# Cross-attention, gated linear attention and a top-2 mixture of experts

A Trainium2 kernel in raw Bass, and a series of changes to it. Each change is traced through the code, then its result is given.

The kernel updates the 16 tiles of 128 rows in three phases: a cross-attention, a gated linear attention, and a feed-forward layer that sends each row to two of eight experts. PE runs the products, ACT and DVE empty PSUM and do the functions and elementwise work, the sync engine loads weights, and gpsimd splits weights, gathers and scatters. In the linear attention, step `r` interleaves the front of round `r` with the back of round `r - 1`, over eight rounds of two tiles. SBUF is placed by hand: a low region is reused by each phase, and a late region lies inside the expert-weight area `w13`, so a `load_expert` has to wait for any tensors under it. All order between engines comes from counted semaphores.

## The inputs

The reference program's inputs, by name, type and shape:

~~~text
x: float32 [64, 32, 256]
ctx_1024: float32 [64, 257, 256]
L0_xattn_Wk: float32 [256, 256]
L0_xattn_Wv: float32 [256, 256]
L0_xattn_bv: float32 [256]
L0_xattn_Wq: float32 [256, 256]
L0_xattn_bq: float32 [256]
L0_xattn_Wo: float32 [256, 256]
L0_xattn_bo: float32 [256]
L0_attn_w_qkv: float32 [256, 3072]
L0_attn_w_gate: float32 [256, 1024]
L0_attn_w_out: float32 [1024, 256]
L0_ffn_gate_w: float32 [8, 256]
L0_ffn_w1: float32 [8, 1024, 256]
L0_ffn_w2: float32 [8, 256, 1024]
L0_ffn_w3: float32 [8, 1024, 256]
~~~

## The kernel

This version passes the check below. Parts that the changes do not touch are left out, as marked.

~~~python
from contextlib import ExitStack
import numpy as np
import concourse.bass as bass
from concourse import mybir
F32 = mybir.dt.float32
F32R = mybir.dt.float32r
I32 = mybir.dt.int32
U32 = mybir.dt.uint32
ALU = mybir.AluOpType
ACT = mybir.ActivationFunctionType
AX = mybir.AxisListType
P = 128
B, T, D = 64, 32, 256
S = 257
DC = D // P
BT = P // T
NT = B // BT
KC = S // P
H, HD = 16, 64
HF = H * HD
FC = HF // P
E, HID = 8, 1024
HC = HID // P
TOP = 2
SLOT_TILES = (TOP * NT * P + E * (P - 1)) // P
SLOTS = SLOT_TILES * P
MAXT = NT
LN_EPS = 1e-5
DEN_EPS = 1e-6
C_ID = 0
C_MASK = C_ID + P
C_TWOS = C_MASK + T
C_LOW = C_TWOS + P
C_ONES = C_LOW + P
C_BATCH = C_ONES + P
C_IOTA = C_BATCH + BT
C_STEP = C_IOTA + E
C_TILE = C_STEP + MAXT
# ... lines 39 to 42 left out
C_END = C_EPS2 + 1
def constants():
# ... lines 45 to 50 left out
    c[:, C_ONES:C_ONES + P] = 1.0
    c[:, C_BATCH:C_BATCH + BT] = p[:, None] // T == np.arange(BT)[None, :]
    c[:, C_IOTA:C_IOTA + E] = np.arange(E)
    c[:, C_STEP:C_STEP + MAXT] = P * np.arange(MAXT)
# ... lines 55 to 59 left out
    return c
def wait(eng, sem, value):
    if isinstance(value, int) and value <= 0:
        return
    eng.wait_ge(sem, value)
def skewed(eng, step, first, lo, hi, last):
    for t in range(first, lo):
        step(t, t % 2)
    with eng.Fori(0, (hi - lo) // 2) as i:
        for u in range(2):
            step(lo + 2 * i + u, (lo + u) % 2)
    for t in range(hi, last):
        step(t, t % 2)
def valid(t, n):
    return not isinstance(t, int) or 0 <= t < n
def program(nc, a, out):
    with ExitStack() as ctx:
        build(nc, ctx, a, out)
def build(nc, ctx, a, out):
    BASE = 16512
    TOP_ADDR = 229344
    EXP_BYTES = 2 * DC * HID * 4
    W13_AT = TOP_ADDR - E * EXP_BYTES
    EARLY = 2
    LATE_AT = W13_AT + EARLY * EXP_BYTES
    slab = ctx.enter_context(nc.sbuf_tensor("slab", [P, (TOP_ADDR - BASE) // 4], F32))
    at = {"low": BASE, "late": LATE_AT}
    def place(name, shape, dtype=F32, where="low"):
        n = 4
        for d in shape[1:]:
            n *= d
        t = nc.alloc_sbuf_tensor_at(name, shape, dtype, offset=at[where])
        at[where] += (n + 31) // 32 * 32
        return t
    con = place("con", [P, C_END])
    bn6 = [place(f"bn6_{i}", [P, NT, 6]) for i in range(3)]
    mean = [place(f"mean{i}", [P, NT]) for i in range(3)]
    rstd = [place(f"rstd{i}", [P, NT]) for i in range(3)]
    half = place("half", [P, NT])
    sq = place("sq", [P, NT])
    eps = place("eps", [P, 1])
    tile_e = place("tile_e", [P, SLOT_TILES], I32)
    slot_row = place("slot_row", [P, SLOT_TILES], I32)
    slot_w = place("slot_w", [P, SLOT_TILES])
    experts_at = at["low"]
    x_all = place("x_all", [P, NT, D])
    gw = place("gw", [P, DC, E])
    w_out = place("w_out", [P, FC, D])
    shared = at["low"]
    w13 = nc.alloc_sbuf_tensor_at("w13", [P, E, 2, DC, HID], F32, offset=W13_AT)
    ident = con[:, C_ID:C_ID + P]
    ones = con[:, C_ONES:C_ONES + P]
    wa_hi = nc.alloc_sbuf_tensor_at("wa_hi", [P, DC, 4 * HF], F32R, offset=TOP_ADDR - 2 * DC * 4 * HF * 4)
    wa_lo = nc.alloc_sbuf_tensor_at("wa_lo", [P, DC, 4 * HF], F32R, offset=TOP_ADDR - DC * 4 * HF * 4)
    SW = 512
    NPIECE = DC * 4 * HF // SW
    assert NPIECE == NT
    wq = place("wq", [P, DC, D], where="late")
    wk = place("wk", [P, DC, D], where="late")
    wv = place("wv", [P, DC, D], where="late")
    wo = place("wo", [P, DC, D], where="late")
    stage = place("stage", [P, 2, SW], where="late")
    ctx_n = place("ctx_n", [P, 2, BT, KC, D], where="late")
    ctx_t = place("ctx_t", [P, 2, BT, DC, S])
    ctx_l = place("ctx_l", [BT, 2, D])
    bqc = place("bqc", [P, DC])
    bvc = place("bvc", [P, DC])
# ... lines 127 to 134 left out
    qkT = place("qkT", [P, 2, DC, P])
    mx = place("mx", [P, 2, 1])
    nmx = place("nmx", [P, 2, 1])
    rs = place("rs", [P, 2, 1])
    rrs = place("rrs", [P, 2, 1])
    prob = place("prob", [P, 2, S + 3])
    p_last = place("p_last", [P, 2, BT])
    pT = place("pT", [P, 2, KC, P])
    pTl = place("pTl", [BT, 2, P])
    cn = place("cn", [P, D])
    cT = place("cT", [P, DC, P])
    zero = place("zero", [P, D])
    assert at["low"] <= W13_AT and at["late"] <= TOP_ADDR - 2 * DC * 4 * HF * 4, (at, W13_AT)
    at["low"], at["late"] = shared, LATE_AT
    att = place("att", [P, 2, FC, 2, T], where="late")
    den = place("den", [P, 2, FC * 2 * T], where="late")
    neg = place("neg", [P, 2, 512], where="late")
    ex = place("ex", [P, 2, 512], where="late")
    xn2 = place("xn2", [P, 2, D], where="late")
    assert at["late"] <= TOP_ADDR - 2 * DC * 4 * HF * 4
    qT = place("qT", [P, FC, 2 * P])
    kT = place("kT", [P, FC, 2 * P])
    xT_hi = place("xT_hi", [P, DC, 2 * P], F32R)
    xT_lo = place("xT_lo", [P, DC, 2 * P], F32R)
    v_sb = place("v_sb", [P, 2, HF])
    goT = place("goT", [P, 2, FC, 2 * P])
    assert at["low"] <= W13_AT, (at, W13_AT)
    PC = 1024
    at["low"] = experts_at + 10 * PC * 4
    at["late"] = LATE_AT
    xn3 = place("xn3", [P, NT, D], where="late")
    assert at["late"] <= LATE_AT + EXP_BYTES
    xT3 = place("xT3", [P, 2, DC, P])
    IN_SLOTS = 4
    sc = place("sc", [P, NT, E])
    m8 = place("m8", [P, NT, 8])
    i8 = place("i8", [P, NT, 8], U32)
    i8f = place("i8f", [P, NT, 8])
    first = place("first", [P, NT, E])
    second = place("second", [P, NT, E])
    both = place("both", [P, NT, E])
    scan = [place(f"scan{i}", [P, NT + 8, E]) for i in range(2)]
    cmp = place("cmp", [P, E, MAXT])
    tiles = [place(f"tiles{i}", [P, 4 + E]) for i in range(2)]
    slot = place("slot", [P, NT, E])
# ... lines 180 to 194 left out
    spare = place("spare", [P, SLOT_TILES])
    assert at["low"] <= W13_AT, (at, W13_AT)
    at["low"] = experts_at
    w_hi = place("w_hi", [P, 6, PC], F32R)
    w_lo = place("w_lo", [P, 6, PC], F32R)
# ... lines 200 to 206 left out
    y_sb = place("y_sb", [P, D])
    assert at["low"] <= W13_AT, (at, W13_AT)
    ps = ctx.enter_context(nc.psum_tensor("ps", [P, 8, 512], F32))
    xn_d = nc.dram_tensor("xn_d", ((NT + 1) * P, D), F32, kind="Internal").ap()
    def sem(name):
        return ctx.enter_context(nc.semaphore(name))
    l_con, l_wx, l_wo, l_z = (sem(n) for n in ("l_con", "l_wx", "l_wo", "l_z"))
    XQ = 4
    l_x = [sem(f"l_x{q}") for q in range(XQ)]
    l_stage = [sem("l_stage0"), sem("l_stage1")]
    l_ctxT = [sem("l_ctxT0"), sem("l_ctxT1")]
    l_ctxN = [sem("l_ctxN0"), sem("l_ctxN1")]
    l_w13 = sem("l_w13")
    s_st, s_var, s_part, s_sqrt, s_rstd, s_bvb, s_mm, s_ev, s_zero, s_split_hi, s_split_lo = (
        sem(n) for n in ("s_st", "s_var", "s_part", "s_sqrt", "s_rstd", "s_bvb", "s_mm", "s_ev", "s_zero", "s_split_hi", "s_split_lo"))
    (x_ln, x_tr, x_xnT, x_qk, x_qkT, x_sc, x_max, x_nmax, x_exp, x_plast, x_pt, x_pT, x_pv, x_norm, x_ct, x_cT,
     x_out, x_bias, x_x1, x_bn) = (sem("x_" + n) for n in (
         "ln", "tr", "xnT", "qk", "qkT", "sc", "max", "nmax", "exp", "plast", "pt", "pT", "pv", "norm", "ct", "cT",
         "out", "bias", "x1", "bn"))
    (a_ln, a_tr, a_hi, a_lo, a_qk, a_neg, a_e, a_qku, a_gt, a_gtu, a_v, a_vu, a_sc, a_att, a_den, a_de, a_rec, a_norm,
     a_num, a_o, a_y, a_x2, a_bn) = (sem("a_" + n) for n in (
         "ln", "tr", "hi", "lo", "qk", "neg", "e", "qk_used", "gate", "gate_used", "v", "v_used", "sc", "att", "den",
         "de", "rec", "norm", "num", "o", "y", "x2", "bn"))
    g_ln, g_tr, g_xT, g_mm, g_sc, g_max, g_idx, r_step, r_d, r_e1, r_sum, r_in, r_tab, r_map, r_done = (
        sem(n) for n in ("g_ln", "g_tr", "g_xT", "g_mm", "g_sc", "g_max", "g_idx", "r_step", "r_d", "r_e1",
                         "r_sum", "r_in", "r_tab", "r_map", "r_done"))
    g_keep = sem("g_keep")
    o_init = sem("o_init")
    (f_xs, f_xtr, f_xh, f_xl, f_up, f_dn, f_uhi, f_ulo, f_dhi, f_dlo, f_silu, f_h, f_t, f_hh, f_hl, f_y,
     f_st) = (sem("f_" + n) for n in (
         "xs", "xtr", "xh", "xl", "up", "dn", "uhi", "ulo", "dhi", "dlo", "silu", "h", "t", "hh", "hl",
         "y", "st"))
    f_w2 = [sem("f_w2a"), sem("f_w2b")]
    block = ctx.enter_context(nc.Block())
    X_LO, X_HI = 4, 12
    @block.sync
    def _(sp):
        for buf, name in ((wq, "Wq"), (wk, "Wk"), (wv, "Wv"), (wo, "WoT")):
            sp.dma_start(buf[:, :, :], a[name].rearrange("(c p) n -> p c n", p=P)).then_inc(l_wx, 16)
        for buf, name in ((bqc, "bq"), (bvc, "bv"), (bor, "bo")):
            sp.dma_start(buf[:, :], a[name]).then_inc(l_wx, 16)
        sp.dma_start(con[:, :], a["con"]).then_inc(l_con, 16)
# ... lines 249 to 251 left out
        def load(t, p):
            if not valid(t, NT):
                return
            wait(sp, x_sc, t - 1)
            sp.dma_start(ctx_t[:, p, :, :, :].rearrange("p b c s -> p (b c s)"), a["ctxT"][t, :, :]).then_inc(l_ctxT[p], 16)
            wait(sp, x_pv, t - 1)
            sp.dma_start(ctx_n[:, p, :, :, :].rearrange("p b c d -> p (b c d)"), a["ctxN"][t, :, :]).then_inc(l_ctxN[p], 16)
            sp.dma_start(ctx_l[:, p, :], a["ctxL"][t, :, :]).then_inc(l_ctxN[p], 16)
            wait(sp, s_split_lo, t - 1)
            sp.dma_start(stage[:, p, :], a["w_a"][:, bass.ds(t * SW, SW)]).then_inc(l_stage[p], 16)
        for t in range(2):
            load(t, t)
        sp.dma_start(w_out[:, :, :], a["w_out"].rearrange("(c p) n -> p c n", p=P)).then_inc(l_wo, 16)
        sp.dma_start(gw[:, :, :], a["gate"].rearrange("(c p) n -> p c n", p=P)).then_inc(l_wo, 16)
        for t in range(2, X_LO):
            load(t, t % 2)
        with sp.Fori(0, (X_HI - X_LO) // 2) as i:
            for u in range(2):
                load(X_LO + 2 * i + u, u)
        for t in range(X_HI, NT):
            load(t, t % 2)
        def load_expert(e):
            sp.dma_start(w13[:, e, :, :, :].rearrange("p w c h -> p (w c h)"), a["w13"][e, :, :]).then_inc(l_w13, 16)
        for e in range(EARLY):
            load_expert(e)
        sp.wait_ge(a_v, 4 * NT // 2)
        for e in range(E // 2, E):
            load_expert(e)
        sp.wait_ge(a_num, NT // 2)
        sp.wait_ge(a_o, BT * NT // 2)
        for e in range(EARLY + 1, E // 2):
            load_expert(e)
        sp.wait_ge(a_x2, NT // 2)
        sp.dma_start(out[0:NT * P, :].rearrange("(t p) d -> p t d", p=P), x_all[:, :, :]).then_inc(o_init, 16)
        for q in range(XQ):
            sp.wait_ge(g_ln, (q + 1) * NT // XQ)
            ts = slice(q * NT // XQ, (q + 1) * NT // XQ)
            sp.dma_start(xn_d[ts.start * P:ts.stop * P, :].rearrange("(t p) d -> p t d", p=P), xn3[:, ts, :]).then_inc(g_keep, 16)
        sp.wait_ge(g_keep, 16 * XQ)
        sp.wait_ge(g_tr, NT)
        load_expert(EARLY)
        def load_w2(t):
            e = sp.value_load(tile_e[0:1, bass.ds(t, 1)], min_val=0, max_val=E - 1)
            for c in range(2):
                wait(sp, f_dlo, 2 * (t - 1) + c + 1)
                sp.dma_start(w2_sb[:, c * HC // 2:(c + 1) * HC // 2, :].rearrange("p c d -> p (c d)"),
                             a["w2"][bass.ds(e, 1), :, c * HC // 2 * D:(c + 1) * HC // 2 * D].rearrange("e p n -> (e p) n")).then_inc(f_w2[c], 16)
        sp.wait_ge(r_done, 1)
# ... lines 300 to 304 left out
    def _(pool):
# ... lines 306 to 312 left out
        with pool.Fori(0, NT // 2) as i:
            for p in range(2):
# ... lines 315 to 321 left out
                pool.tensor_tensor(lo_all[:, bass.ds(t * SW, SW)], stage[:, p, :],
                                   hi_all[:, bass.ds(t * SW, SW)].bitcast(F32), ALU.subtract).then_inc(s_split_lo, 1)
        def gather(t):
            if not valid(t, SLOT_TILES):
                return
            wait(pool, f_xtr, t)
            pool.indirect_dma_start(xs_sb[:, :], None, xn_d, bass.IndirectOffsetOnAxis(slot_row[:, t:t + 1], 0)).then_inc(f_xs, 16)
# ... lines 329 to 332 left out
        def scatter(t):
            if not valid(t, SLOT_TILES):
                return
            pool.wait_ge(f_y, t + 1)
            wait(pool, f_st, 16 * t)
            pool.indirect_dma_start(out, bass.IndirectOffsetOnAxis(slot_row[:, t:t + 1], 0), y_sb[:, :], None,
                                    compute_op=ALU.add).then_inc(f_st, 16)
# ... lines 340 to 345 left out
    def _(pe):
        def mm3(dst, l_hi, l_lo, r_hi, r_lo, first, last):
            pe.matmul(dst, l_hi, r_hi, start=first, stop=False)
            pe.matmul(dst, l_hi, r_lo, start=False, stop=False)
            return pe.matmul(dst, l_lo, r_hi, start=False, stop=last)
# ... lines 351 to 372 left out
        def tr(t, p):
            if not valid(t, NT):
                return
            wait(pe, x_ln, t + 1)
            wait(pe, x_xnT, t)
            for dc in range(DC):
                m = pe.transpose(ps[:, 2, dc * P:(dc + 1) * P], xn[:, p, dc * P:(dc + 1) * P], ident)
            m.then_inc(x_tr, 1)
# ... lines 381 to 401 left out
        def p_tr(t, p):
            if not valid(t, NT):
                return
            wait(pe, x_plast, t + 1)
            wait(pe, x_pT, t)
            for kc in range(KC):
                pe.transpose(ps[:, 4, kc * P:(kc + 1) * P], prob[:, p, kc * P:(kc + 1) * P], ident)
            pe.transpose(ps[0:BT, 4, KC * P:(KC + 1) * P], p_last[:, p, :], ident).then_inc(x_pt, 1)
        def pv(t, p):
            if not valid(t, NT):
# ... lines 412 to 416 left out
            for kc in range(KC):
                for b in range(BT):
                    m = pe.matmul(ps[b * T:(b + 1) * T, 5, 0:D], pT[:, p, kc, b * T:(b + 1) * T], ctx_n[:, p, b, kc, :],
                                  start=False, stop=kc == KC - 1, tile_position=(0, b * T), skip_group_check=True)
            m.then_inc(x_pv, 1)
        def c_tr(t, p):
            if not valid(t, NT):
                return
            wait(pe, x_norm, t + 1)
            wait(pe, x_cT, t)
            for dc in range(DC):
                m = pe.transpose(ps[:, 6, dc * P:(dc + 1) * P], cn[:, dc * P:(dc + 1) * P], ident)
            m.then_inc(x_ct, 1)
        def proj(t, p):
            if not valid(t, NT):
                return
            wait(pe, x_cT, t + 1)
            wait(pe, x_x1, t)
            for dc in range(DC):
                m = pe.matmul(ps[:, 7, 0:D], cT[:, dc, :], w_vo[:, dc, :], start=dc == 0, stop=dc == DC - 1)
            m.then_inc(x_out, 1)
        def xstep(t, p):
            scores(t, p)
            tr(t + 2, p)
            pv(t - 1, 1 - p)
            qk(t + 1, 1 - p)
            p_tr(t, p)
            c_tr(t - 1, 1 - p)
            proj(t - 2, p)
        skewed(pe, xstep, -2, X_LO, X_HI, NT + 2)
        NR = NT // 2
        def a_trs(r):
            if not valid(r, NR):
                return
            wait(pe, a_ln, 2 * r + 2)
            wait(pe, a_o, 4 * r - 4)
            for dc in range(DC):
                for s in range(2):
                    m = pe.transpose(ps[:, 7, dc * 2 * P + s * P:dc * 2 * P + (s + 1) * P],
                                     xn2[:, s, dc * P:(dc + 1) * P], ident)
            m.then_inc(a_tr, 1)
        def across(bank, f):
            for half in range(2):
                cols = slice(f + half * P, f + (half + 1) * P)
                for dc in range(DC):
                    m = mm3(ps[:, bank, half * 2 * P:(half + 1) * 2 * P], wa_hi[:, dc, cols], wa_lo[:, dc, cols],
                            xT_hi[:, dc, :], xT_lo[:, dc, :], dc == 0, dc == DC - 1)
            return m
        def a_qks(r, ns):
            for n in ns:
                if n < 4:
                    wait(pe, a_vu, 4 * (r - 1) + n + 1)
                else:
                    wait(pe, a_qku, 8 * r + n - 3)
                across(n % 4, (n % 2) * HF + (n // 2) * 2 * P).then_inc(a_qk, 1)
        def a_gates(r):
            for n in range(4):
                wait(pe, a_qku, 8 * r + n + 5)
                across(n, 3 * HF + n * 2 * P).then_inc(a_gt, 1)
        def a_values(r):
            for n in range(4):
                s, j = n // 2, n % 2
                wait(pe, a_gtu, 4 * r + n + 1)
                f = 2 * HF + j * 512
                for dc in range(DC):
                    m = mm3(ps[:, n, :], xT_hi[:, dc, s * P:(s + 1) * P], xT_lo[:, dc, s * P:(s + 1) * P],
                            wa_hi[:, dc, f:f + 512], wa_lo[:, dc, f:f + 512], dc == 0, dc == DC - 1)
                m.then_inc(a_v, 1)
        def a_scores(r):
            wait(pe, a_qku, 8 * r + 8)
            wait(pe, a_o, 4 * r)
            for s in range(2):
                for c in range(FC):
                    for b in range(BT):
                        tok = slice(s * P + b * T, s * P + (b + 1) * T)
                        for h in range(2):
                            rows = slice(h * HD, (h + 1) * HD)
                            m = pe.matmul(ps[b * T:(b + 1) * T, 4 + h, (s * FC + c) * T:(s * FC + c + 1) * T],
                                          kT[rows, c, tok], qT[rows, c, tok], start=True, stop=True,
                                          tile_position=(h * HD, b * T))
            m.then_inc(a_sc, 1)
        def a_dens(r):
            wait(pe, a_att, 2 * r + 2)
            for s in range(2):
                pe.matmul(ps[:, 4 + s, :], con[:, C_TWOS:C_TWOS + P], att[:, s, :, :, :].rearrange("p c h t -> p (c h t)"),
                          start=True, stop=True).then_inc(a_den, 1)
        def a_nums(r):
            wait(pe, a_norm, 2 * r + 2)
            wait(pe, a_x2, r)
            wait(pe, a_vu, 4 * r + 4)
            for s in range(2):
                for c in range(FC):
                    for h in range(2):
                        for b in range(BT):
                            rows = slice(b * T, (b + 1) * T)
                            m = pe.matmul(ps[h * HD:(h + 1) * HD, 4 + b, (2 * c + s) * T:(2 * c + s + 1) * T],
                                          v_sb[rows, s, (2 * c + h) * HD:(2 * c + h + 1) * HD], att[rows, s, c, h, :],
                                          start=True, stop=True, tile_position=(b * T, h * HD))
            m.then_inc(a_num, 1)
        def a_proj(r, u):
            wait(pe, a_o, 4 * r + 4)
            for s in range(2):
                for c in range(FC):
                    m = pe.matmul(ps[:, 6, s * D:(s + 1) * D], goT[:, u, c, s * P:(s + 1) * P], w_out[:, c, :],
                                  start=c == 0, stop=c == FC - 1)
            m.then_inc(a_y, 1)
        def astep(r, u):
            now, before = valid(r, NR), valid(r - 1, NR)
            if now:
                wait(pe, a_lo, r + 1)
                a_qks(r, range(0, 2))
            if before:
                a_dens(r - 1)
            if now:
                a_qks(r, range(2, 8))
                a_gates(r)
            if before:
                a_nums(r - 1)
            if now:
                a_values(r)
            a_trs(r + 1)
            if before:
                a_proj(r - 1, 1 - u)
            if now:
                a_scores(r)
        a_trs(0)
        pe.wait_ge(s_split_lo, NPIECE)
        pe.wait_ge(l_wo, 32)
        for r in range(NR + 1):
            astep(r, r % 2)
# ... lines 547 to 572 left out
        def xtr(t):
            if not valid(t, SLOT_TILES):
                return
            wait(pe, f_xs, 16 * (t + 1))
            wait(pe, f_xl, t)
            for dc in range(DC):
                m = pe.transpose(ps[:, 6, dc * P:(dc + 1) * P], xs_sb[:, dc * P:(dc + 1) * P], ident)
            m.then_inc(f_xtr, 1)
        def up(t):
# ... lines 582 to 584 left out
            for c in range(4):
                wait(pe, f_silu if c % 2 == 0 else f_h, 2 * t - 1 + c // 2)
                wait(pe, f_ulo, 4 * t + c + 1)
                for dc in range(DC):
                    cols = slice(dc * 512, (dc + 1) * 512)
                    m = mm3(ps[:, c, :], xh[:, dc, :], xl[:, dc, :], w_hi[:, c, cols], w_lo[:, c, cols],
                            dc == 0, dc == DC - 1)
                m.then_inc(f_up, 1)
        def down(t):
# ... lines 594 to 597 left out
            for c in range(HC):
                half_ = c // (HC // 2)
                if c % (HC // 2) == 0:
                    wait(pe, f_dlo, 2 * t + half_ + 1)
                cols = slice(c % (HC // 2) * D, (c % (HC // 2) + 1) * D)
                m = mm3(ps[:, 7, 0:D], hh[:, c, :], hl[:, c, :], w_hi[:, 4 + half_, cols], w_lo[:, 4 + half_, cols],
                        c == 0, c == HC - 1)
                if c % (HC // 2) == HC // 2 - 1:
                    m.then_inc(f_dn, 1)
        def htr(t):
            if not valid(t, SLOT_TILES):
                return
            wait(pe, f_h, 2 * t + 2)
            wait(pe, f_hl, t)
            for c in range(HC):
                m = pe.transpose(ps[:, 4 + c // 4, (c % 4) * P:(c % 4 + 1) * P], h_sb[:, c * P:(c + 1) * P], ident)
            m.then_inc(f_t, 1)
        def fstep(t):
            up(t)
            xtr(t + 1)
            down(t - 1)
            htr(t)
# ... lines 620 to 627 left out
    def _(act):
        act.wait_ge(s_mm, 1)
        act.activation(m_qk[:, :, :], ps[:, 0, :].rearrange("p (c d) -> p c d", c=DC), ACT.Copy).then_inc(s_ev, 1)
        act.wait_ge(s_mm, 2)
        act.activation(c_qk[:, :], ps[:, 1, 0:DC], ACT.Copy).then_inc(s_ev, 1)
        act.wait_ge(s_mm, 3)
        act.activation(w_vo[:, :, :], ps[:, 2, :].rearrange("p (c d) -> p c d", c=DC), ACT.Copy).then_inc(s_ev, 1)
        act.wait_ge(s_mm, 4)
        act.activation(bias[:, :], ps[:, 3, 0:D], ACT.Copy).then_inc(s_ev, 3)
        def deviation(n):
            act.wait_ge(s_var, n + 1)
            act.activation(rstd[n][:, :], rstd[n][:, :], ACT.Sqrt, bias=eps[:, 0:1]).then_inc(s_sqrt, 1)
        deviation(0)
        def xT_ev(t, p):
            if not valid(t, NT):
                return
            wait(act, x_tr, t + 1)
            wait(act, x_qk, t - 1)
            act.activation(xnT[:, p, :, :], ps[:, 2, 0:D].rearrange("p (c d) -> p c d", c=DC), ACT.Copy).then_inc(x_xnT, 1)
        def qk_ev(t, p):
            if not valid(t, NT):
                return
            wait(act, x_qk, t + 1)
            wait(act, x_sc, t - 1)
            for dc in range(DC):
                m = act.activation(qkT[:, p, dc, :], ps[:, 3, dc * P:(dc + 1) * P], ACT.Identity, bias=c_qk[:, dc:dc + 1])
            m.then_inc(x_qkT, 1)
        def exp(t, p):
            if not valid(t, NT):
                return
            wait(act, x_nmax, t + 1)
            wait(act, x_pt, t - 1)
            act.activation(prob[:, p, 0:S], ps[:, p, 0:S], ACT.Exp, bias=nmx[:, p, :], scale=D ** -0.5,
                           accum_out=rs[:, p, :]).then_inc(x_exp, 1)
        def pT_ev(t, p):
            if not valid(t, NT):
                return
            wait(act, x_pt, t + 1)
            wait(act, x_pv, t - 1)
            act.activation(pT[:, p, :, :], ps[:, 4, 0:KC * P].rearrange("p (c d) -> p c d", c=KC), ACT.Copy)
            act.activation(pTl[:, p, :], ps[0:BT, 4, KC * P:(KC + 1) * P], ACT.Copy).then_inc(x_pT, 1)
        def cT_ev(t, p):
            if not valid(t, NT):
                return
            wait(act, x_ct, t + 1)
            wait(act, x_out, t)
            act.activation(cT[:, :, :], ps[:, 6, 0:D].rearrange("p (c d) -> p c d", c=DC), ACT.Copy).then_inc(x_cT, 1)
        def xstep(t, p):
            xT_ev(t + 2, p)
            exp(t, p)
            qk_ev(t + 1, 1 - p)
            pT_ev(t, p)
            cT_ev(t - 1, 1 - p)
        skewed(act, xstep, -2, X_LO, X_HI, NT + 1)
        deviation(1)
        NR = NT // 2
        def a_hi_ev(r):
            if not valid(r, NR):
                return
            wait(act, a_tr, r + 1)
            wait(act, a_v, 4 * r)
            act.activation(xT_hi[:, :, :], ps[:, 7, :].rearrange("p (c d) -> p c d", c=DC), ACT.Copy).then_inc(a_hi, 1)
        def elu_parts(r, ns):
            for n in ns:
                wait(act, a_qk, 8 * r + n + 1)
                wait(act, a_e, 8 * r + n - 1)
                act.activation(neg[:, n % 2, :], ps[:, n % 4, :], ACT.Relu, scale=-1.0).then_inc(a_neg, 1)
                wait(act, a_neg, 8 * r + n + 1)
                wait(act, a_qku, 8 * r + n - 1)
                act.activation(ex[:, n % 2, :], neg[:, n % 2, :], ACT.Exp, scale=-1.0).then_inc(a_e, 1)
        def den_ev(r):
            for s in range(2):
                wait(act, a_den, 2 * r + s + 1)
                act.activation(den[:, s, :], ps[:, 4 + s, :], ACT.Identity, bias=con[:, C_EPS2:C_EPS2 + 1]).then_inc(a_de, 1)
        def astep(r, u):
            now, before = valid(r, NR), valid(r - 1, NR)
            if now:
                elu_parts(r, range(0, 2))
            if before:
                den_ev(r - 1)
            if now:
                elu_parts(r, range(2, 8))
                for n in range(4):
                    wait(act, a_gt, 4 * r + n + 1)
                    wait(act, a_y, r - 1)
                    act.activation(goT[:, u, 2 * n:2 * n + 2, :].rearrange("p c n -> p (c n)"), ps[:, n, :], ACT.Tanh,
                                   scale=0.5).then_inc(a_gtu, 1)
                for n in range(4):
                    s, j = n // 2, n % 2
                    wait(act, a_v, 4 * r + n + 1)
                    wait(act, a_num, r)
                    act.activation(v_sb[:, s, j * 512:(j + 1) * 512], ps[:, n, :], ACT.Copy).then_inc(a_vu, 1)
            a_hi_ev(r + 1)
        a_hi_ev(0)
        for r in range(NR + 1):
            astep(r, r % 2)
        deviation(2)
        def gstep(t, p):
            wait(act, g_tr, t + 1)
            wait(act, g_mm, t - 1)
            act.activation(xT3[:, p, :, :], ps[:, p, 0:D].rearrange("p (c d) -> p c d", c=DC), ACT.Copy).then_inc(g_xT, 1)
        skewed(act, gstep, 0, 4, NT, NT)
        act.wait_ge(r_d, 1)
        act.activation(e1[:, :], dv[:, :], ACT.Exp).then_inc(r_e1, 1)
        def up_hi(t, cs, e):
            if not valid(t, SLOT_TILES):
                return
            for c in cs:
                wait(act, f_up, 4 * (t - 1) + c + 1)
                act.activation(w_hi[:, c, :].rearrange("p (c n) -> p c n", c=DC),
                               w13[:, bass.ds(e, 1), c % 2, :, c // 2 * 512:(c // 2 + 1) * 512].rearrange("p a c n -> p (a c) n"),
                               ACT.Copy).then_inc(f_uhi, 1)
        def down_hi(t):
            if not valid(t, SLOT_TILES):
                return
            for c in range(2):
                wait(act, f_w2[c], 16 * (t + 1))
                wait(act, f_dn, 2 * (t - 1) + c + 1)
                src = w2_sb[:, c * HC // 2:(c + 1) * HC // 2, :].rearrange("p c d -> p (c d)")
                act.activation(w_hi[:, 4 + c, :], src, ACT.Copy).then_inc(f_dhi, 1)
        def silu(t, j):
            if not valid(t, SLOT_TILES):
                return
            wait(act, f_up, 4 * t + 2 * j + 1)
            wait(act, f_t, t)
            act.activation(h_sb[:, j * 512:(j + 1) * 512], ps[:, 2 * j, :], ACT.Silu).then_inc(f_silu, 1)
        def x_hi(t):
            if not valid(t, SLOT_TILES):
                return
            wait(act, f_xtr, t + 1)
            wait(act, f_up, 4 * t)
            act.activation(xh[:, :, :], ps[:, 6, 0:D].rearrange("p (c d) -> p c d", c=DC), ACT.Copy).then_inc(f_xh, 1)
        def y_ev(t):
            if not valid(t, SLOT_TILES):
                return
            wait(act, f_dn, 2 * t + 2)
            wait(act, f_st, 16 * t)
            act.activation(y_sb[:, :], ps[:, 7, 0:D], ACT.Identity, scale=slot_w[:, bass.ds(t, 1)]).then_inc(f_y, 1)
        def h_hi(t):
            if not valid(t, SLOT_TILES):
                return
            wait(act, f_t, t + 1)
            act.activation(hh[:, :, :], ps[:, 4:6, :].rearrange("p a (c d) -> p (a c) d", c=4), ACT.Copy).then_inc(f_hh, 1)
        def expert(t):
            return act.value_load(tile_e[0:1, bass.ds(t, 1)], min_val=0, max_val=E - 1) if valid(t, SLOT_TILES) else None
# ... lines 773 to 795 left out
    def _(dve):
        def row(t):
            return x_all[:, bass.ds(t, 1), :].rearrange("p a d -> p (a d)")
        def stats_of(t, n, done):
            dve.bn_stats(bn6[n][:, bass.ds(t, 1), :].rearrange("p a d -> p (a d)"), row(t)).then_inc(done, 1)
        def variance(n, done):
            even, odd = (lambda k: bn6[n][:, :, k]), (lambda k: bn6[n][:, :, 3 + k])
            dve.wait_ge(done, NT)
            dve.tensor_tensor(mean[n][:, :], even(1), odd(1), ALU.add).then_inc(s_part, 1)
            dve.tensor_tensor(half[:, :], even(1), odd(1), ALU.subtract).then_inc(s_part, 1)
            dve.tensor_tensor(rstd[n][:, :], even(2), odd(2), ALU.add).then_inc(s_part, 1)
            dve.wait_ge(s_part, 7 * n + 3)
# ... lines 808 to 817 left out
        def normed(dst, t, n, done):
            dve.tensor_scalar(dst, row(t), mean[n][:, bass.ds(t, 1)], rstd[n][:, bass.ds(t, 1)],
                              ALU.subtract, ALU.mult).then_inc(done, 1)
        dve.memset(eps[:, :], LN_EPS)
        for q in range(XQ):
# ... lines 823 to 830 left out
        def ln(t, p):
            if not valid(t, NT):
                return
            wait(dve, x_tr, t - 1)
            normed(xn[:, p, :], t, 0, x_ln)
        def maxes(t, p):
            if not valid(t, NT):
                return
            wait(dve, x_sc, t + 1)
            dve.reduce_max(mx[:, p, :], ps[:, p, 0:S], AX.X).then_inc(x_max, 1)
            dve.wait_ge(x_max, t + 1)
            dve.tensor_scalar(nmx[:, p, :], mx[:, p, :], -(D ** -0.5), None, ALU.mult).then_inc(x_nmax, 1)
        def last_row(t, p):
            if not valid(t, NT):
                return
            wait(dve, x_exp, t + 1)
            dve.reciprocal(rrs[:, p, :], rs[:, p, :])
            dve.tensor_scalar(p_last[:, p, :], con[:, C_BATCH:C_BATCH + BT], prob[:, p, S - 1:S], None,
                              ALU.mult).then_inc(x_plast, 1)
        def norm(t, p):
            if not valid(t, NT):
                return
            wait(dve, x_pv, t + 1)
            wait(dve, x_plast, t + 1)
            wait(dve, x_ct, t)
            dve.tensor_scalar(cn[:, :], ps[:, 5, 0:D], rrs[:, p, :], None, ALU.mult).then_inc(x_norm, 1)
        def x1(t, p):
            if not valid(t, NT):
                return
            wait(dve, x_out, t + 1)
            wait(dve, x_bias, t + 1)
            dve.tensor_tensor(row(t), ps[:, 7, 0:D], row(t), ALU.add).then_inc(x_x1, 1)
# ... lines 863 to 874 left out
        NR = NT // 2
        def a_lns(r):
            if not valid(r, NR):
                return
            wait(dve, a_tr, r)
            for s in range(2):
                normed(xn2[:, s, :], 2 * r + s, 1, a_ln)
        def a_lo_ev(r):
            if not valid(r, NR):
                return
            wait(dve, a_hi, r + 1)
            dve.tensor_tensor(xT_lo[:, :, :], ps[:, 7, :].rearrange("p (c d) -> p c d", c=DC), xT_hi[:, :, :].bitcast(F32),
                              ALU.subtract).then_inc(a_lo, 1)
        def masks(r):
            mask = con[:, C_MASK:C_MASK + T].rearrange("p (a b t) -> p a b t", a=1, b=1).to_broadcast([P, 2, FC, T])
            wait(dve, a_sc, r + 1)
            for h in range(2):
                dve.tensor_tensor(att[:, :, :, h, :], ps[:, 4 + h, :].rearrange("p (s c t) -> p s c t", s=2, c=FC), mask,
                                  ALU.mult).then_inc(a_att, 1)
        def elu(r, n):
            if not valid(r, NR):
                return
            wait(dve, a_e, 8 * r + n + 1)
            wait(dve, a_sc, r)
            dst = kT if n % 2 else qT
            dve.scalar_tensor_tensor(dst[:, n // 2 * 2:n // 2 * 2 + 2, :].rearrange("p c n -> p (c n)"), ps[:, n % 4, :], 0.0,
                                     ex[:, n % 2, :], ALU.max, ALU.add).then_inc(a_qku, 1)
        def recip(r, k):
            if not valid(r, NR):
                return
            s, half_ = k // 2, slice(k % 2 * 256, (k % 2 + 1) * 256)
            wait(dve, a_de, 2 * r + s + 1)
            dve.reciprocal(den[:, s, half_], den[:, s, half_]).then_inc(a_rec, 1)
        def norm_att(r):
            for s in range(2):
                wait(dve, a_rec, 4 * r + 2 * s + 2)
                a = att[:, s, :, :, :].rearrange("p c h t -> p (c h t)")
                dve.tensor_tensor(a, a, den[:, s, :], ALU.mult).then_inc(a_norm, 1)
        def gated(r, u):
            wait(dve, a_num, r + 1)
            for b in range(BT):
                g = goT[:, u, :, :].rearrange("p c (s b t) -> p (c s) b t", s=2, b=BT)[:, :, b, :]
                num = ps[:, 4 + b, :].rearrange("p (n t) -> p n t", t=T)
                dve.scalar_tensor_tensor(g, g, 1.0, num, ALU.add, ALU.mult).then_inc(a_o, 1)
        def x2(r):
            rows = x_all[:, bass.ds(2 * r, 2), :].rearrange("p a d -> p (a d)")
            wait(dve, a_y, r + 1)
            dve.tensor_tensor(rows, ps[:, 6, :], rows, ALU.add).then_inc(a_x2, 1)
        def astep(r, u):
            before = valid(r - 1, NR)
            if before:
                masks(r - 1)
            elu(r, 0)
            elu(r, 1)
            recip(r - 1, 0)
            elu(r, 2)
            recip(r - 1, 1)
            elu(r, 3)
            elu(r, 4)
            recip(r - 1, 2)
            elu(r, 5)
            elu(r, 6)
            recip(r - 1, 3)
            elu(r, 7)
            if before:
                norm_att(r - 1)
            a_lns(r + 1)
            if before:
                gated(r - 1, 1 - u)
            a_lo_ev(r + 1)
            if before:
                x2(r - 1)
                wait(dve, a_x2, r)
                for s in range(2):
                    stats_of(2 * (r - 1) + s, 2, a_bn)
        dve.wait_ge(s_split_lo, NPIECE)
        dve.wait_ge(l_z, 32)
        a_lns(0)
        a_lo_ev(0)
        for r in range(NR + 1):
            astep(r, r % 2)
        def up_lo(t, cs, e):
            if not valid(t, SLOT_TILES):
                return
            for c in cs:
                wait(dve, f_uhi, 4 * t + c + 1)
                dve.tensor_tensor(w_lo[:, c, :].rearrange("p (c n) -> p c n", c=DC),
                                  w13[:, bass.ds(e, 1), c % 2, :, c // 2 * 512:(c // 2 + 1) * 512].rearrange("p a c n -> p (a c) n"),
                                  w_hi[:, c, :].bitcast(F32).rearrange("p (c n) -> p c n", c=DC), ALU.subtract).then_inc(f_ulo, 1)
        def expert(t):
            return dve.value_load(tile_e[0:1, bass.ds(t, 1)], min_val=0, max_val=E - 1) if valid(t, SLOT_TILES) else None
        variance(2, a_bn)
        def g_lns(t, p):
            if not valid(t, NT):
                return
            normed(xn3[:, bass.ds(t, 1), :].rearrange("p a d -> p (a d)"), t, 2, g_ln)
        def pick(t, p):
            if not valid(t, NT):
                return
            wait(dve, g_mm, t + 1)
            dve.tensor_copy(sc[:, bass.ds(t, 1), :].rearrange("p a n -> p (a n)"), ps[:, 2 + p, 0:E]).then_inc(g_sc, 1)
        def gstep(t, p):
            g_lns(t + 2, p)
            pick(t, p)
# ... lines 979 to 987 left out
        def link(m):
            steps[0] += 1
            m.then_inc(r_step, 1)
            dve.wait_ge(r_step, steps[0])
        dve.tensor_tensor(dv[:, :], m8[:, :, 1], m8[:, :, 0], ALU.subtract).then_inc(r_d, 1)
        link(dve.tensor_copy(i8f[:, :, :], i8[:, :, :]))
        iota = con[:, C_IOTA:C_IOTA + E].rearrange("p (a e) -> p a e", a=1).to_broadcast([P, NT, E])
# ... lines 995 to 1061 left out
        def down_lo(t):
            if not valid(t, SLOT_TILES):
                return
            for c in range(2):
                wait(dve, f_dhi, 2 * t + c + 1)
                src = w2_sb[:, c * HC // 2:(c + 1) * HC // 2, :].rearrange("p c d -> p (c d)")
                dve.tensor_tensor(w_lo[:, 4 + c, :], src, w_hi[:, 4 + c, :].bitcast(F32), ALU.subtract).then_inc(f_dlo, 1)
        def times(t, j):
            if not valid(t, SLOT_TILES):
                return
            wait(dve, f_up, 4 * t + 2 * j + 2)
            wait(dve, f_silu, 2 * t + j + 1)
            cols = slice(j * 512, (j + 1) * 512)
            dve.tensor_tensor(h_sb[:, cols], h_sb[:, cols], ps[:, 2 * j + 1, :], ALU.mult).then_inc(f_h, 1)
        def x_lo(t):
            if not valid(t, SLOT_TILES):
                return
            wait(dve, f_xh, t + 1)
            dve.tensor_tensor(xl[:, :, :], ps[:, 6, 0:D].rearrange("p (c d) -> p c d", c=DC), xh[:, :, :].bitcast(F32),
                              ALU.subtract).then_inc(f_xl, 1)
        def h_lo(t):
            if not valid(t, SLOT_TILES):
                return
            wait(dve, f_hh, t + 1)
            dve.tensor_tensor(hl[:, :, :], ps[:, 4:6, :].rearrange("p a (c d) -> p (a c) d", c=4), hh[:, :, :].bitcast(F32),
                              ALU.subtract).then_inc(f_hl, 1)
        def fstep(t):
            e = expert(t + 1)
# ... lines 1090 to 1104 left out
def kernel(x, ctx_1024, L0_xattn_Wk, L0_xattn_Wv, L0_xattn_bv, L0_xattn_Wq, L0_xattn_bq, L0_xattn_Wo, L0_xattn_bo,
# ... lines 1106 to 1129 left out
    for name, value in arrays.items():
        value = np.ascontiguousarray(value)
        ins[f"in_{name}"] = value
        args[name] = nc.dram_tensor(f"in_{name}", value.shape, F32, kind="ExternalInput").ap()
    out = nc.dram_tensor("out_x", ((NT + 1) * P, D), F32, kind="ExternalOutput").ap()
# ... lines 1135 to 1138 left out
~~~

## The check

Each version is built for the chip and then run in the instruction-level simulator with its race detector on. The run must end, and the outputs must be finite and agree with the reference within bounds. A version can fail by a data race (a PSUM bank conflict among them), a semaphore race, a deadlock, NaN or inf, wrong values, a read of memory that it has not written, or a refusal by the build. The simulator fills memory that was never written with NaN and refuses most reads of bytes that still belong to an earlier tile.

## Change 1, to the kernel above

~~~diff
--- before.py
+++ after.py
@@ -104,6 +104,7 @@
     experts_at = at["low"]
     x_all = place("x_all", [P, NT, D])
     gw = place("gw", [P, DC, E])
+    w_out_hi = nc.alloc_sbuf_tensor_at("w_out_hi", [P, FC, D], F32R, offset=at["low"])
     w_out = place("w_out", [P, FC, D])
     shared = at["low"]
     w13 = nc.alloc_sbuf_tensor_at("w13", [P, E, 2, DC, HID], F32, offset=W13_AT)
@@ -150,14 +151,17 @@
     den = place("den", [P, 2, FC * 2 * T], where="late")
     neg = place("neg", [P, 2, 512], where="late")
     ex = place("ex", [P, 2, 512], where="late")
-    xn2 = place("xn2", [P, 2, D], where="late")
+    w_out_lo = place("w_out_lo", [P, FC, D], F32R, "late")
+    goh = place("goh", [P, FC, 2 * P], F32R, "late")
     assert at["late"] <= TOP_ADDR - 2 * DC * 4 * HF * 4
     qT = place("qT", [P, FC, 2 * P])
     kT = place("kT", [P, FC, 2 * P])
     xT_hi = place("xT_hi", [P, DC, 2 * P], F32R)
     xT_lo = place("xT_lo", [P, DC, 2 * P], F32R)
     v_sb = place("v_sb", [P, 2, HF])
+    gol = nc.alloc_sbuf_tensor_at("gol", [P, 2, FC, 2 * P], F32R, offset=at["low"])
     goT = place("goT", [P, 2, FC, 2 * P])
+    xn2 = place("xn2", [P, 2, D])
     assert at["low"] <= W13_AT, (at, W13_AT)
     PC = 1024
     at["low"] = experts_at + 10 * PC * 4
@@ -227,6 +231,7 @@
      a_num, a_o, a_y, a_x2, a_bn) = (sem("a_" + n) for n in (
          "ln", "tr", "hi", "lo", "qk", "neg", "e", "qk_used", "gate", "gate_used", "v", "v_used", "sc", "att", "den",
          "de", "rec", "norm", "num", "o", "y", "x2", "bn"))
+    a_gh, a_gl, a_wh, a_wl, a_wr = (sem("a_" + n) for n in ("gate_hi", "gate_lo", "w_out_hi", "w_out_lo", "w_out_round"))
     g_ln, g_tr, g_xT, g_mm, g_sc, g_max, g_idx, r_step, r_d, r_e1, r_sum, r_in, r_tab, r_map, r_done = (
         sem(n) for n in ("g_ln", "g_tr", "g_xT", "g_mm", "g_sc", "g_max", "g_idx", "r_step", "r_d", "r_e1",
                          "r_sum", "r_in", "r_tab", "r_map", "r_done"))
@@ -514,11 +519,13 @@
                                           start=True, stop=True, tile_position=(b * T, h * HD))
             m.then_inc(a_num, 1)
         def a_proj(r, u):
-            wait(pe, a_o, 4 * r + 4)
+            wait(pe, a_gl, 4 * r + 4)
+            wait(pe, a_wr, 4)
             for s in range(2):
+                rows = slice(s * P, (s + 1) * P)
                 for c in range(FC):
-                    m = pe.matmul(ps[:, 6, s * D:(s + 1) * D], goT[:, u, c, s * P:(s + 1) * P], w_out[:, c, :],
-                                  start=c == 0, stop=c == FC - 1)
+                    m = mm3(ps[:, 6, s * D:(s + 1) * D], goh[:, c, rows], gol[:, u, c, rows], w_out_hi[:, c, :], w_out_lo[:, c, :],
+                            c == 0, c == FC - 1)
             m.then_inc(a_y, 1)
         def astep(r, u):
             now, before = valid(r, NR), valid(r - 1, NR)
@@ -695,6 +702,20 @@
                 wait(act, a_neg, 8 * r + n + 1)
                 wait(act, a_qku, 8 * r + n - 1)
                 act.activation(ex[:, n % 2, :], neg[:, n % 2, :], ACT.Exp, scale=-1.0).then_inc(a_e, 1)
+        def pair(t, n):
+            return t[:, 2 * n:2 * n + 2, :].rearrange("p c n -> p (c n)")
+        def w_out_round():
+            act.wait_ge(l_wo, 32)
+            for n in range(4):
+                act.activation(pair(goh, n), pair(w_out, n), ACT.Copy).then_inc(a_wh, 1)
+            for n in range(4):
+                act.wait_ge(a_wl, n + 1)
+                act.activation(pair(w_out_hi, n), pair(goh, n).bitcast(F32), ACT.Copy).then_inc(a_wr, 1)
+        def gated_hi(r, u):
+            wait(act, a_o, 4 * r + 4)
+            wait(act, a_y, r)
+            for n in range(4):
+                act.activation(pair(goh, n), pair(goT[:, u, :, :], n), ACT.Copy).then_inc(a_gh, 1)
         def den_ev(r):
             for s in range(2):
                 wait(act, a_den, 2 * r + s + 1)
@@ -712,12 +733,18 @@
                     wait(act, a_y, r - 1)
                     act.activation(goT[:, u, 2 * n:2 * n + 2, :].rearrange("p c n -> p (c n)"), ps[:, n, :], ACT.Tanh,
                                    scale=0.5).then_inc(a_gtu, 1)
+                if before:
+                    gated_hi(r - 1, 1 - u)
                 for n in range(4):
                     s, j = n // 2, n % 2
                     wait(act, a_v, 4 * r + n + 1)
                     wait(act, a_num, r)
                     act.activation(v_sb[:, s, j * 512:(j + 1) * 512], ps[:, n, :], ACT.Copy).then_inc(a_vu, 1)
+            elif before:
+                gated_hi(r - 1, 1 - u)
             a_hi_ev(r + 1)
+            if r == 0:
+                w_out_round()
         a_hi_ev(0)
         for r in range(NR + 1):
             astep(r, r % 2)
@@ -916,6 +943,17 @@
                 g = goT[:, u, :, :].rearrange("p c (s b t) -> p (c s) b t", s=2, b=BT)[:, :, b, :]
                 num = ps[:, 4 + b, :].rearrange("p (n t) -> p n t", t=T)
                 dve.scalar_tensor_tensor(g, g, 1.0, num, ALU.add, ALU.mult).then_inc(a_o, 1)
+        def pair(t, n):
+            return t[:, 2 * n:2 * n + 2, :].rearrange("p c n -> p (c n)")
+        def gated_lo(r, u):
+            for n in range(4):
+                wait(dve, a_gh, 4 * r + n + 1)
+                dve.tensor_tensor(pair(gol[:, u, :, :], n), pair(goT[:, u, :, :], n), pair(goh, n).bitcast(F32), ALU.subtract).then_inc(a_gl, 1)
+        def w_out_lows():
+            for n in range(4):
+                dve.wait_ge(a_wh, n + 1)
+                dve.tensor_tensor(pair(w_out_lo, n), pair(w_out, n), pair(goh, n).bitcast(F32),
+                                  ALU.subtract).then_inc(a_wl, 1)
         def x2(r):
             rows = x_all[:, bass.ds(2 * r, 2), :].rearrange("p a d -> p (a d)")
             wait(dve, a_y, r + 1)
@@ -941,7 +979,10 @@
             a_lns(r + 1)
             if before:
                 gated(r - 1, 1 - u)
+                gated_lo(r - 1, 1 - u)
             a_lo_ev(r + 1)
+            if r == 0:
+                w_out_lows()
             if before:
                 x2(r - 1)
                 wait(dve, a_x2, r)
~~~

The output projection becomes a three-product `mm3` over rounded high and low parts of the gated values and of `w_out`, with new buffers, semaphores and a moved `xn2`. Two things are to be checked: whether `w_out_round` and `w_out_lows` finish with each pair of `w_out` and `goh` before it is overwritten, and whether `load_expert` writes over `goh` and `w_out_lo` only after their last read.

`w_out_hi` is allocated at the offset of `w_out`. `w_out_round` copies four pairs of `w_out` into `goh`, one `a_wh` each, and `w_out_lows` subtracts pair `n` after `a_wh` reaches `n + 1`. The copy into `w_out_hi` pair `n` waits for `a_wl` at `n + 1`, so both readers of that `w_out` pair are done. `goh` is next written by `gated_hi(0)`, behind all four `a_wl` waits, which cover DVE's reads, and behind ACT's own `a_neg` waits in `elu_parts(1)`, which cover its copies out of `goh`. This place holds.

`att`, `den`, `neg` and `ex` take 4 × 4,096 bytes, which is expert 2's slot. `w_out_lo` and `goh`, 8,192 bytes each, fill expert 3's slot, the one that `range(EARLY + 1, E // 2)` loads. Its guards are `a_num` 8 and `sp.wait_ge(a_o, BT * NT // 2)`, which is 32. `gated(7)` brings `a_o` to 32, and `gated_hi(7)` waits for that same 32 before it writes `goh`.

Nothing orders the expert DMA against that write, so the two race on `goh`. `a_proj(7)` reads `goh` and `w_out_lo` equally unguarded, but behind `a_gl` 32, after `gated_hi(7)`.

Verdict: it fails with a data race.

Result: the version failed with a data race.

~~~text
RaceCondition: Single-core race (core 0)
WRITE(goh_107) without proper synchronization with prior op WRITE(w13_69) that updates l_w13 to 112, but this WRITE only waited on l_w13 >= 0. The prior op is SDMA packets on HWDGE queue of SP (qSPDynamicHW) engines 0,1,2,3,4,5,6,7,8,9,10,11,12,13,14,15 (#84 on engine 0).
Prior Instruction I-294 :  SP DMACopy wait:S[a_o]>=32 out=[dt.float32@w13_69_set+12288:[[32768, 128], [1, 4096]]] in=[dt.float32@in_w13_set+1572864:[[4096, 128], [1, 4096]]] queue=qSPDynamicHW mode=Copy oob_is_err=True cce_op=AluOpType.bypass single_packet=False ant_dge_precooked=True  update:S[l_w13]+=16
[cut]
~~~

## Change 2, to the kernel above

~~~diff
--- before.py
+++ after.py
@@ -104,6 +104,7 @@
     experts_at = at["low"]
     x_all = place("x_all", [P, NT, D])
     gw = place("gw", [P, DC, E])
+    w_out_hi = nc.alloc_sbuf_tensor_at("w_out_hi", [P, FC, D], F32R, offset=at["low"])
     w_out = place("w_out", [P, FC, D])
     shared = at["low"]
     w13 = nc.alloc_sbuf_tensor_at("w13", [P, E, 2, DC, HID], F32, offset=W13_AT)
@@ -150,14 +151,17 @@
     den = place("den", [P, 2, FC * 2 * T], where="late")
     neg = place("neg", [P, 2, 512], where="late")
     ex = place("ex", [P, 2, 512], where="late")
-    xn2 = place("xn2", [P, 2, D], where="late")
+    w_out_lo = place("w_out_lo", [P, FC, D], F32R, "late")
+    goh = place("goh", [P, FC, 2 * P], F32R, "late")
     assert at["late"] <= TOP_ADDR - 2 * DC * 4 * HF * 4
     qT = place("qT", [P, FC, 2 * P])
     kT = place("kT", [P, FC, 2 * P])
     xT_hi = place("xT_hi", [P, DC, 2 * P], F32R)
     xT_lo = place("xT_lo", [P, DC, 2 * P], F32R)
     v_sb = place("v_sb", [P, 2, HF])
+    gol = nc.alloc_sbuf_tensor_at("gol", [P, 2, FC, 2 * P], F32R, offset=at["low"])
     goT = place("goT", [P, 2, FC, 2 * P])
+    xn2 = place("xn2", [P, 2, D])
     assert at["low"] <= W13_AT, (at, W13_AT)
     PC = 1024
     at["low"] = experts_at + 10 * PC * 4
@@ -227,6 +231,7 @@
      a_num, a_o, a_y, a_x2, a_bn) = (sem("a_" + n) for n in (
          "ln", "tr", "hi", "lo", "qk", "neg", "e", "qk_used", "gate", "gate_used", "v", "v_used", "sc", "att", "den",
          "de", "rec", "norm", "num", "o", "y", "x2", "bn"))
+    a_gh, a_gl, a_wh, a_wl, a_wr = (sem("a_" + n) for n in ("gate_hi", "gate_lo", "w_out_hi", "w_out_lo", "w_out_round"))
     g_ln, g_tr, g_xT, g_mm, g_sc, g_max, g_idx, r_step, r_d, r_e1, r_sum, r_in, r_tab, r_map, r_done = (
         sem(n) for n in ("g_ln", "g_tr", "g_xT", "g_mm", "g_sc", "g_max", "g_idx", "r_step", "r_d", "r_e1",
                          "r_sum", "r_in", "r_tab", "r_map", "r_done"))
@@ -278,7 +283,7 @@
         for e in range(E // 2, E):
             load_expert(e)
         sp.wait_ge(a_num, NT // 2)
-        sp.wait_ge(a_o, BT * NT // 2)
+        sp.wait_ge(a_y, NT // 2)
         for e in range(EARLY + 1, E // 2):
             load_expert(e)
         sp.wait_ge(a_x2, NT // 2)
@@ -514,11 +519,13 @@
                                           start=True, stop=True, tile_position=(b * T, h * HD))
             m.then_inc(a_num, 1)
         def a_proj(r, u):
-            wait(pe, a_o, 4 * r + 4)
+            wait(pe, a_gl, 4 * r + 4)
+            wait(pe, a_wr, 4)
             for s in range(2):
+                rows = slice(s * P, (s + 1) * P)
                 for c in range(FC):
-                    m = pe.matmul(ps[:, 6, s * D:(s + 1) * D], goT[:, u, c, s * P:(s + 1) * P], w_out[:, c, :],
-                                  start=c == 0, stop=c == FC - 1)
+                    m = mm3(ps[:, 6, s * D:(s + 1) * D], goh[:, c, rows], gol[:, u, c, rows], w_out_hi[:, c, :], w_out_lo[:, c, :],
+                            c == 0, c == FC - 1)
             m.then_inc(a_y, 1)
         def astep(r, u):
             now, before = valid(r, NR), valid(r - 1, NR)
@@ -695,6 +702,20 @@
                 wait(act, a_neg, 8 * r + n + 1)
                 wait(act, a_qku, 8 * r + n - 1)
                 act.activation(ex[:, n % 2, :], neg[:, n % 2, :], ACT.Exp, scale=-1.0).then_inc(a_e, 1)
+        def pair(t, n):
+            return t[:, 2 * n:2 * n + 2, :].rearrange("p c n -> p (c n)")
+        def w_out_round():
+            act.wait_ge(l_wo, 32)
+            for n in range(4):
+                act.activation(pair(goh, n), pair(w_out, n), ACT.Copy).then_inc(a_wh, 1)
+            for n in range(4):
+                act.wait_ge(a_wl, n + 1)
+                act.activation(pair(w_out_hi, n), pair(goh, n).bitcast(F32), ACT.Copy).then_inc(a_wr, 1)
+        def gated_hi(r, u):
+            wait(act, a_o, 4 * r + 4)
+            wait(act, a_y, r)
+            for n in range(4):
+                act.activation(pair(goh, n), pair(goT[:, u, :, :], n), ACT.Copy).then_inc(a_gh, 1)
         def den_ev(r):
             for s in range(2):
                 wait(act, a_den, 2 * r + s + 1)
@@ -712,12 +733,18 @@
                     wait(act, a_y, r - 1)
                     act.activation(goT[:, u, 2 * n:2 * n + 2, :].rearrange("p c n -> p (c n)"), ps[:, n, :], ACT.Tanh,
                                    scale=0.5).then_inc(a_gtu, 1)
+                if before:
+                    gated_hi(r - 1, 1 - u)
                 for n in range(4):
                     s, j = n // 2, n % 2
                     wait(act, a_v, 4 * r + n + 1)
                     wait(act, a_num, r)
                     act.activation(v_sb[:, s, j * 512:(j + 1) * 512], ps[:, n, :], ACT.Copy).then_inc(a_vu, 1)
+            elif before:
+                gated_hi(r - 1, 1 - u)
             a_hi_ev(r + 1)
+            if r == 0:
+                w_out_round()
         a_hi_ev(0)
         for r in range(NR + 1):
             astep(r, r % 2)
@@ -916,6 +943,17 @@
                 g = goT[:, u, :, :].rearrange("p c (s b t) -> p (c s) b t", s=2, b=BT)[:, :, b, :]
                 num = ps[:, 4 + b, :].rearrange("p (n t) -> p n t", t=T)
                 dve.scalar_tensor_tensor(g, g, 1.0, num, ALU.add, ALU.mult).then_inc(a_o, 1)
+        def pair(t, n):
+            return t[:, 2 * n:2 * n + 2, :].rearrange("p c n -> p (c n)")
+        def gated_lo(r, u):
+            for n in range(4):
+                wait(dve, a_gh, 4 * r + n + 1)
+                dve.tensor_tensor(pair(gol[:, u, :, :], n), pair(goT[:, u, :, :], n), pair(goh, n).bitcast(F32), ALU.subtract).then_inc(a_gl, 1)
+        def w_out_lows():
+            for n in range(4):
+                dve.wait_ge(a_wh, n + 1)
+                dve.tensor_tensor(pair(w_out_lo, n), pair(w_out, n), pair(goh, n).bitcast(F32),
+                                  ALU.subtract).then_inc(a_wl, 1)
         def x2(r):
             rows = x_all[:, bass.ds(2 * r, 2), :].rearrange("p a d -> p (a d)")
             wait(dve, a_y, r + 1)
@@ -941,7 +979,10 @@
             a_lns(r + 1)
             if before:
                 gated(r - 1, 1 - u)
+                gated_lo(r - 1, 1 - u)
             a_lo_ev(r + 1)
+            if r == 0:
+                w_out_lows()
             if before:
                 x2(r - 1)
                 wait(dve, a_x2, r)
~~~

The output projection becomes a three-product `mm3` over high and low parts of the gated values and `w_out`, and one sync wait moves from `a_o` to `a_y`. Two things are to be checked: whether the wait on `a_y` covers every access to the bytes the following `load_expert` calls overwrite, and whether `gated_hi`, `gated_lo` and `a_proj` wait on one another without a cycle.

`w_out_lo` and `goh` start 16,384 bytes into the late region at 8,192 bytes each, exactly expert 3's slot, the only one `range(EARLY + 1, E // 2)` loads. `a_proj` adds one `a_y` on its last matmul, so 8 means `a_proj(7)`. Matmuls complete in program order (the Trainium skill, TensorE page), so PE's reads are over. `a_proj(7)` itself waited for `a_gl` 32, behind which lie all writes and DVE reads of `goh`, and for `a_wr` 4, behind which lies `w_out_lo`. Expert 2's slot, last used by `xn3`, is loaded after `g_keep` 64 and `g_tr` 16. The wait covers the bytes.

In step `r`, `gated_hi(r - 1)` waits for `a_o` 4r from `gated(r - 1)`, which needs `a_nums(r - 1)`. That needs `a_norm` 2r, ahead of `gated` on DVE, and `a_x2` r − 1 and `a_vu` 4r from step `r - 1`. The `a_y` r − 1 that `gated_hi(r - 1)` waits for is `a_proj(r - 2)`.

`gated_lo(r - 1)` then feeds `a_proj(r - 1)`. Before it, `a_values(r)` needs only Tanh's `a_gtu`, ahead of `gated_hi`, and `a_trs(r + 1)` needs `a_ln` and `a_o`, ahead of `gated_lo`. No edge returns.

Verdict: it passes the check.

Result: the version passed the check.

## Change 3, on top of change 2

~~~diff
--- before.py
+++ after.py
@@ -948,11 +948,12 @@
         def gated_lo(r, u):
             for n in range(4):
                 wait(dve, a_gh, 4 * r + n + 1)
-                dve.tensor_tensor(pair(gol[:, u, :, :], n), pair(goT[:, u, :, :], n), pair(goh, n).bitcast(F32), ALU.subtract).then_inc(a_gl, 1)
+                g = pair(goT[:, u, :, :], n)
+                dve.tensor_tensor(g, g.bitcast(F32), pair(goh, n).bitcast(F32), ALU.subtract).then_inc(a_gl, 1)
         def w_out_lows():
             for n in range(4):
                 dve.wait_ge(a_wh, n + 1)
-                dve.tensor_tensor(pair(w_out_lo, n), pair(w_out, n), pair(goh, n).bitcast(F32),
+                dve.tensor_tensor(pair(w_out_lo, n), pair(w_out, n).bitcast(F32), pair(goh, n).bitcast(F32),
                                   ALU.subtract).then_inc(a_wl, 1)
         def x2(r):
             rows = x_all[:, bass.ds(2 * r, 2), :].rearrange("p a d -> p (a d)")
~~~

`gated_lo` now writes its difference through the `goT` view instead of the `gol` view of the same bytes, and two operands gain `bitcast(F32)`. Two things are to be checked: whether the bytes that `a_proj` reads as `gol` are written in the form an F32R matmul operand requires, and whether `pair(w_out, n).bitcast(F32)` in `w_out_lows` names the same elements as before.

`gol` is allocated at the offset of `goT`, so two tiles share one set of bytes. In the version it starts from, `gated_lo` writes `gol` and `a_proj` reads `gol`. After the diff the Tanh activation, `gated` and `gated_lo` all write through `goT`, an F32 tile, and no line writes `gol`.

`a_proj(0, 0)` passes its waits for `a_gl` 4 and `a_wr` 4. The third product of its first `mm3` takes `gol[:, u, c, rows]` as `l_lo`, over bytes last written as `goT`. The check refuses most reads of bytes that still belong to an earlier tile, this matmul operand's included, and it stops there. The difference is also stored as F32, never through an F32R output. The second name alone would not harm a chip, since the Trainium skill's SBUF page makes an operand a start address with steps.

`w_out` is already F32, so `pair(w_out, n).bitcast(F32)` names the same 512 elements. DVE reads them after `a_wh` `n + 1`, and `w_out_hi` pair `n` is written after `a_wl` `n + 1`. This place holds.

Verdict: it reads memory that it has not written, or goes out of bounds.

Result: the version read memory that it had not written, or went out of bounds.

~~~text
RuntimeError: Attempt to read data for sbuf tensor gol_113 (id: 71) accessed memory that's potentially conflicting with
  - goT_114 (line 91, 
~~~
